# A change to a kernel

A Trainium2 kernel in raw Bass. Each change is traced through the code before it is run; then its result is given, and at the end why.

## The inputs

From the reference program:

~~~python
kernel_name = 'mk_recurrent_d2_jaxref_r8_7eb036'
~~~

The reference program's inputs, by name, type and shape:

~~~text
L0_attn_x: float32 [32, 256, 128]
L0_attn_Wq: float32 [128, 128]
L0_attn_Wk: float32 [128, 128]
L0_attn_Wv: float32 [128, 128]
L0_attn_Wo: float32 [128, 128]
L0_ffn_centroids: float32 [8, 128]
L0_ffn_ln_g: float32 [8, 128]
L0_ffn_ln_b: float32 [8, 128]
L0_ffn_W1: float32 [8, 128, 512]
L0_ffn_b1: float32 [8, 512]
L0_ffn_W2: float32 [8, 512, 128]
L0_ffn_b2: float32 [8, 128]
L1_attn_w_r: float32 [128, 128]
L1_attn_w_k: float32 [128, 128]
L1_attn_w_v: float32 [128, 128]
L1_attn_w_g: float32 [128, 128]
L1_attn_w_o: float32 [128, 128]
L1_attn_time_maa_k: float32 [128]
L1_attn_time_maa_v: float32 [128]
L1_attn_time_maa_r: float32 [128]
L1_attn_time_maa_g: float32 [128]
L1_attn_time_decay: float32 [16]
L1_attn_time_faaaa: float32 [16]
L1_attn_ln_g: float32 [128]
L1_attn_ln_b: float32 [128]
L1_ffn_gate_w: float32 [128, 8]
L1_ffn_gate_b: float32 [8]
L1_ffn_w1: float32 [8, 128, 512]
L1_ffn_b1: float32 [8, 512]
L1_ffn_w2: float32 [8, 512, 128]
L1_ffn_b2: float32 [8, 128]
~~~

## The kernel

This version passes the check below. Parts that the changes do not touch are left out, as marked.

~~~python
from collections import namedtuple
from contextlib import ExitStack
import concourse.bass as bass
from concourse import mybir
ALU = mybir.AluOpType
ACT = mybir.ActivationFunctionType
F32 = mybir.dt.float32
I32 = mybir.dt.int32
U32 = mybir.dt.uint32
AX = mybir.AxisListType
P = 128
B, L, D = 32, 256, 128
TOK = B * L
NT = TOK // P
GT = 4
G = NT // GT
GW = GT * P
E, F = 8, 512
FC = F // P
HEADS, HN = 16, 8
SLOT = 256
HALVES = SLOT // P
CHOICES = (1, 2)
TILES = tuple(TOK * c // SLOT + E - 1 for c in CHOICES)
MAXT = max(TILES)
THR = TOK // SLOT
ROW = D + 2
NO_TOKEN = 2 * TOK
# ... lines 29 to 34 stand in the diff
HUGE = 3.0e38
ENGINES = 5
# ... lines 37 to 40 left out
CREDIT = 2
# ... lines 42 to 44 left out
C_LNB = C_LNG + E
C_CENT = C_LNB + E
# ... lines 47 to 49 left out
class Steps:
    def __init__(self, sem, per=0):
        self.sem, self.per, self.base, self.n = sem, per, 0, 0
    def at(self, i):
        assert self.n in (0, self.per), (self.n, self.per)
        self.base, self.n = i * self.per, 0
    def one(self):
        self.n += 1
        return 1
    def all(self):
        return self.base + self.n
def program(nc, a, out):
    with ExitStack() as ctx:
# ... lines 63 to 66 left out
        X = sb("X", [P, NT, D])
        XN = sb("XN", [P, NT, D])
        S = sb("S", [P, NT, D])
# ... lines 70 to 72 left out
        COLS = sb("COLS", [P, P])
        IDENT = sb("IDENT", [P, P])
# ... lines 75 to 87 left out
        GB = sb("GB", [P, E])
        GWT = sb("GWT", [P, E])
# ... lines 90 to 101 left out
        def carve(space=None, begin=0):
            space = ARENA if space is None else space
            at, words = [begin], space.shape[-1]
# ... lines 105 to 117 left out
        PS = ctx.enter_context(nc.psum_tensor("PS", [P, 8, 512], F32))
        disp = [nc.dram_tensor(f"disp{la}", (FILLS[la] * P * FILL, ROW), F32, kind="Internal").ap() for la in range(2)]
        ybuf = nc.dram_tensor("ybuf", (3 * TOK + P * FILL, D), F32, kind="Internal").ap()
# ... lines 121 to 126 left out
        params_in = sem("params_in")
# ... lines 128 to 140 left out
        x_in = [sem(f"x_in{i}") for i in range(2)]
# ... lines 142 to 145 left out
        LNS = [some(la, "ln_steps var_made sd_made rs_made xn_made xn_kept xn_turned xt_made logits_made lg_kept")
               for la in range(2)]
        w1_made = sem("w1_made")
# ... lines 149 to 153 left out
        got = [sem(f"got{q}") for q in range(YB)]
        FF = [some(la, "turned xf_made h_made "
                       "hid_made y_made dst_steps b2_made par_made y_kept y_out0 y_out1") for la in range(2)]
        CB = [some(la, "u_steps u_made silu_made post_steps x_made") for la in range(2)]
        AT = some("a0", "xs_in0 xs_in1 turned xt_made qkv_made ek_made eq_made v_made phi_steps phi_made "
                        "aug_made masked num_made out_steps out_made o_turned ot_kept s_made s_kept")
        RW = some("a1", "xs_in0 xs_in1 turned xt_made mix_steps mixed kv_proj r_proj g_made k_kept v_kept r_kept "
                        "g_kept kv_made chunk_steps prod_made red_made gn_steps sq_in sq_made "
                        "sd_in sd_made yn_made yt_made ya_made yg_made s_made s_kept pad_zeroed")
        def rounds(eng, first, count, body, ways=2, turns=1):
            with eng.Fori(0, count // (ways * turns)) as it:
                for u in range(ways * turns):
                    q = (first + u) % ways
                    body(it * (ways * turns) + (first + u), q, it * turns + (first + u) // ways)
# ... lines 168 to 173 left out
        def hold(eng, s, value):
            eng.wait_ge(s, value)
            eng.sem_inc(passed, 1)
        def barrier(eng, n):
            eng.drain().then_inc(phase_done, 1)
            eng.wait_ge(phase_done, ENGINES * n)
        def row(arr, g, j):
            return arr[:, bass.ds(g * GT + j, 1), :].rearrange("p a d -> p (a d)")
        def grp(arr, g):
            return arr[:, bass.ds(g * GT, GT), :]
        t1 = carve()
        XN_ST = [t1(GT, D) for _ in range(2)]
# ... lines 186 to 191 stand in the diff
        EXPO = t1(2 * P)
        t2 = carve(S[:].rearrange("p a d -> p (a d)"), NT * D // 2 - 512)
        LG = t2(NT, E)
        RA, RB, RC, RD = [t2(NT, E) for _ in range(4)]
# ... lines 196 to 215 left out
        F_W2 = [t4(FC, D) for _ in range(WB)]
        F_D = [t4(HALVES, ROW) for _ in range(WB)]
        F_C = [t4(HALVES) for _ in range(2)]
        F_X = [t4(SLOT) for _ in range(2)]
        F_H = [t4(FC, SLOT) for _ in range(2)]
# ... lines 221 to 226 stand in the diff
        C_S = [t5(GT, D) for _ in range(2)]
        C_O = [t5(GT, D) for _ in range(2)]
        C_T = [t5(GT, D) for _ in range(2)]
        t6 = carve()
        R_XS = [t6(GT, D) for _ in range(2)]
# ... lines 232 to 250 left out
        def sp_attention_loads(sp, la, dst, sems, turned, src, ahead):
# ... lines 252 to 260 left out
            def both(g, par, use):
                load(g + ahead, (par + ahead) % 2, use)
                stage(g, par, use)
# ... lines 264 to 316 left out
        def pool_store_y(pool, la):
            f = FF[la]
            def store(t, q, use):
                hold(pool, f.y_kept, t + CREDIT + 1)
                for h in range(HALVES):
                    pool.indirect_dma_start(
                        out=ybuf, out_offset=bass.IndirectOffsetOnAxis(ap=DST[:, q, h:h + 1], axis=0),
                        in_=F_Y[q % 2][:, h, :], in_offset=None).then_inc((f.y_out0, f.y_out1)[q % 2], 16)
            tile_rounds(pool, 0, TILES[la], store)
            pool.wait_ge(f.y_out0, 16 * HALVES * ((TILES[la] + 1) // 2))
            pool.wait_ge(f.y_out1, 16 * HALVES * (TILES[la] // 2))
# ... lines 328 to 336 stand in the diff
                hold(pool, CB[1].x_made, g + CREDIT + 1)
                pool.dma_start(out_dram[:, bass.ds(g * GT, GT), :], C_O[par]).then_inc(out_done[par], 16)
            def body(g, q, use):
                second_choice(g, q, use)
                store(g - 2, q % 2)
# ... lines 342 to 344 left out
            rounds(pool, 3, G - YB, body, YB)
            body(G - 1, YB - 1, G // YB - 1)
            for g in (G - 2, G - 1):
# ... lines 348 to 391 stand in the diff
            oh = RA.rearrange("p t e -> p (t e)")
            pe.matmul(PS[:, 4, :], UPPER[:], oh, start=True, stop=True)
            pe.matmul(PS[:, 5, :], ONES[:], oh, start=True, stop=True).then_inc(r.ranks_made, 1)
            pe.wait_ge(ranks_kept, la + 1)
        def pe_linear_attention(pe):
            xs_in = (AT.xs_in0, AT.xs_in1)
            pe.sem_inc(AT.turned, CREDIT)
            pe.sem_inc(AT.s_made, CREDIT)
            def turn(g, par, use):
                pe.wait_ge(xs_in[par], 16 * (use + 1))
                pe.wait_ge(AT.xt_made, g)
                for j in range(GT):
                    last = pe.transpose(PS[:, 0, j * P:(j + 1) * P], A_XS[par][:, j, :], IDENT[:])
                last.then_inc(AT.turned, 1)
            def project(g, par):
                pe.wait_ge(AT.xt_made, g + 1)
# ... lines 408 to 414 left out
            def sums(g, par):
                pe.wait_ge(AT.phi_made, g + 1)
                pe.wait_ge(AT.v_made, g + 1)
                pe.wait_ge(AT.masked, g)
                for s in range(2):
                    for h in range(2):
                        last = pe.matmul(PS[:, 4, s * 256:s * 256 + D + HEADS], A_KF[par][:, 2 * s + h, :],
                                         A_VA[par][:, 2 * s + h, :], start=(h == 0), stop=(h == 1))
                last.then_inc(AT.aug_made, 1)
            def apply(g, par):
                pe.wait_ge(AT.masked, g + 1)
                pe.wait_ge(AT.out_made, g)
                for j in range(GT):
                    last = pe.matmul(A_ND[:, j, 0:D + HEADS], A_QF[par][:, j * P:(j + 1) * P],
                                     A_M[:, j // 2, :], start=True, stop=True)
                last.then_inc(AT.num_made, 1)
# ... lines 431 to 442 left out
            def body(g, par, use, first=False, left=2):
                if left > 0:
                    project(g + 1, 1 - par)
                sums(g, par)
                if not first:
                    turn_back(g - 1)
                if left > 1:
                    turn(g + 2, par, use + 1)
                apply(g, par)
                if not first:
                    final(g - 1)
# ... lines 454 to 464 left out
        def pe_experts(pe, la):
# ... lines 466 to 486 left out
            def result(t, q, use):
                par = q % 2
                pe.wait_ge(f.hid_made, t + CREDIT + 1)
                pe.wait_ge(f.y_kept, t + 1)
                for h in range(HALVES):
                    for c in range(FC):
                        last = pe.matmul(PS[:, 6 + par, h * D:(h + 1) * D], F_H[par][:, c, h * P:(h + 1) * P],
                                         F_W2[q][:, c, :], start=(c == 0), stop=(c == FC - 1))
                last.then_inc(f.y_made, 1)
            def body(t, q, use):
                turn(t + 1, (q + 1) % WB, use + (q + 1) // WB)
                hidden(t, q, use)
                result(t - 1, (q - 1) % WB, use + (q - 1) // WB)
# ... lines 500 to 506 left out
        def pe_recurrence(pe):
# ... lines 508 to 533 left out
            def chunk(g, par, c):
# ... lines 535 to 537 left out
                for h in range(4):
                    kv = KV[par].rearrange("p (h t q) -> p h t q", t=GT, q=64)[:, 4 * c + h, :, :]
                    ps = PS[:, 4 + 2 * (c % 2) + h // 2, (h % 2) * 256:(h % 2 + 1) * 256]
# ... lines 541 to 582 left out
        def all_groups(eng, body):
            body(0, 0, 0, (0, 0, 1, 1))
            body(1, 1, 0, (0, 1, 1, 1))
# ... lines 586 to 593 stand in the diff
                act.wait_ge(s.var_made, i + 1)
                nc.scalar.activation(SM[par][:, 6, cols], SM[par][:, 5, cols], ACT.Sqrt).then_inc(s.sd_made, 1)
            def keep(i, par, use):
                hold(act, s.xn_made, i + 1)
                nc.scalar.activation(grp(XN, use + par * (G // 2)), XN_ST[par], ACT.Copy).then_inc(s.xn_kept, 1)
                act.wait_ge(s.xn_turned, i + CREDIT + 1)
                act.wait_ge(s.logits_made, i + 1)
                nc.scalar.activation(XT_ST[par].rearrange("p a b -> p (a b)"), PS[:, par, :], ACT.Copy
                                     ).then_inc(s.xt_made, 1)
            def second(i, par, use):
                act.wait_ge(nb_made, i - 1)
                for j in range(GT):
                    last = nc.scalar.activation(
# ... lines 607 to 638 stand in the diff
                nc.scalar.activation(A_XT[par].rearrange("p a b -> p (a b)"), PS[:, 0, :], ACT.Copy
                                     ).then_inc(AT.xt_made, 1)
            def exps(g, par):
# ... lines 642 to 644 left out
                nc.scalar.activation(A_VA[par][:, :, 0:D], kv[:, :, 1, :], ACT.Copy).then_inc(AT.v_made, 1)
                nc.scalar.activation(A_E2.rearrange("p a b -> p (a b)"), PS[:, 1, :], ACT.Exp
                                     ).then_inc(AT.eq_made, 1)
            def keep_out(g):
                act.wait_ge(AT.o_turned, g + 1)
                nc.scalar.activation(A_OT, PS[:, 7, :], ACT.Copy).then_inc(AT.ot_kept, 1)
# ... lines 651 to 654 left out
            def body(g, par, use, first=False, left=2):
                if left > 0:
                    exps(g + 1, 1 - par)
                if not first:
                    keep_out(g - 1)
                if left > 1:
                    keep_turned(g + 2, par)
                if not first:
                    keep_s(g - 1)
# ... lines 664 to 673 left out
        def act_experts(act, la, func):
            f = FF[la]
            act.sem_inc(f.hid_made, CREDIT)
            def body(t, q, use):
                par = q % 2
                act.wait_ge(f.h_made, t + CREDIT + 1)
                act.wait_ge(f.par_made, t + 1)
                act.wait_ge(f.y_made, t + 1)
                for c in range(FC):
                    last = nc.scalar.activation(
                        F_H[par][:, c, :], PS[:, 2 + 2 * par + c // 2, (c % 2) * SLOT:(c % 2 + 1) * SLOT],
# ... lines 685 to 692 stand in the diff
                nc.scalar.activation(C_S[par], C_U[par], ACT.Silu).then_inc(b.silu_made, 1)
            rounds(act, 0, G, body)
        def act_recurrence(act):
            def keep_turned(g, par):
                act.wait_ge(RW.turned, g + CREDIT + 1)
                nc.scalar.activation(R_XT[par][:, :, 1:L + 1], PS[:, 0, :].rearrange("p (s t) -> p s t", s=2),
                                     ACT.Copy).then_inc(RW.xt_made, 1)
            def keep_kvr(g, par):
                act.wait_ge(RW.kv_proj, g + 1)
                act.wait_ge(RW.kv_made, g)
                for ps, dst, s in ((1, R_K, RW.k_kept), (2, R_V, RW.v_kept), (3, R_R[par], RW.r_kept)):
                    if ps == 3:
                        act.wait_ge(RW.r_proj, g + 1)
                    nc.scalar.activation(dst.rearrange("p (h t n) -> p t h n", t=GT, n=HN),
                                         PS[:, ps, :].rearrange("p (t h n) -> p t h n", t=GT, n=HN),
                                         ACT.Copy).then_inc(s, 1)
            def gates(g, par, first=False):
# ... lines 710 to 712 left out
                nc.scalar.activation(R_G[par], PS[:, 0, :], ACT.Silu).then_inc(RW.g_kept, 1)
            def squares(g):
                act.wait_ge(RW.sq_in, g + 1)
                nc.scalar.activation(R_SQ, R_YC, ACT.Square).then_inc(RW.sq_made, 1)
# ... lines 717 to 742 left out
            act.sem_inc(RW.s_kept, CREDIT)
# ... lines 744 to 750 left out
            keep_s(G - 2)
            squares(G - 1)
# ... lines 753 to 807 stand in the diff
                    hold(v, s.rs_made, i + 1)
                    hold(v, s.xn_kept, i + 1)
                    hold(v, s.xn_turned, i + 1)
                ins = v.tensor_scalar(XN_ST[par][:, j, :], row(X, use + par * (G // 2), j),
                                      SM[par][:, 0, j:j + 1], SM[par][:, 7, j:j + 1], ALU.subtract, ALU.mult)
                if j == GT - 1:
                    ins.then_inc(s.xn_made, 1)
# ... lines 815 to 822 stand in the diff
                for j in range(GT):
                    if stages[j]:
                        stages[j]()
                    if of_norm and j == 0 and cols.stop == 2 * GT:
                        second_bias(i, par)
                    if of_norm and cols.start == 0:
# ... lines 829 to 862 stand in the diff
            def step(ins):
                ins.then_inc(r.rt_steps, k.one())
                v.wait_ge(r.rt_steps, k.all())
            ie = IE8[:].unsqueeze(1).to_broadcast([P, NT, E])
            wide = lambda ap: ap.unsqueeze(2).to_broadcast([P, NT, E])
            def choose():
# ... lines 869 to 882 left out
                else:
                    v.tensor_tensor(RA, OH[0], OH[1], ALU.add).then_inc(r.onehot_made, 1)
# ... lines 885 to 891 left out
            def keep_ranks():
                v.wait_ge(r.ranks_made, 1)
                v.tensor_copy(RD.rearrange("p t e -> p (t e)"), PS[:, 4, :])
                ins = v.tensor_copy(RB.rearrange("p t e -> p (t e)"), PS[:, 5, :])
# ... lines 896 to 927 left out
        def dve_linear_attention(v):
# ... lines 929 to 931 left out
            choose, _, keep_ranks, running_totals, begins, slots, tiles = dve_route(v, 0)
# ... lines 933 to 963 left out
            def body(g, par, use, final_group=False):
                mask(g)
                if not final_group:
                    phi(g + 1, 1 - par)
                divide(g)
# ... lines 969 to 987 left out
        def dve_experts(v, la):
# ... lines 989 to 992 left out
            def destinations(t, q, use):
# ... lines 994 to 997 left out
                number, first = F_D[q][:, :, D], F_D[q][:, :, D + 1]
# ... lines 999 to 1009 left out
            def inputs(t, q, use):
# ... lines 1011 to 1022 left out
                ps = PS[:, par, 0:SLOT]
# ... lines 1024 to 1035 left out
            def result(t, q, use):
                par = q % 2
                v.wait_ge(f.y_made, t + CREDIT + 1)
# ... lines 1039 to 1042 left out
                ps = PS[:, 6 + par, 0:SLOT].rearrange("p (h d) -> p h d", d=D)
                v.tensor_tensor(F_Y[par], ps, F_B2[par].unsqueeze(1).to_broadcast([P, HALVES, D]), ALU.add
                                ).then_inc(f.y_kept, 1)
            def body(t, q, use):
                e = inputs(t + 1, (q + 1) % WB, use + (q + 1) // WB)
                result(t - 1, (q - 1) % WB, use + (q - 1) // WB)
                out_bias(e, t + 1, (q + 1) % 2)
            for t in range(2):
                out_bias(inputs(t, t, 0), t, t)
# ... lines 1052 to 1081 stand in the diff
                    hold(v, b.x_made, CREDIT + g - 1)
# ... lines 1083 to 1099 stand in the diff
            body(1, 1, 0)
            body(2, 2, 0)
            rounds(v, 3, G - YB, body, YB)
            body(G - 1, YB - 1, G // YB - 1)
            body(G, 0, G // YB, final_group=True)
        def dve_recurrence(v):
# ... lines 1106 to 1110 left out
            v.sem_inc(RW.prod_made, CREDIT)
            def differences(g, par):
                v.wait_ge(RW.xt_made, g + 1)
                v.wait_ge(RW.mixed, g)
                v.tensor_tensor(R_XX.rearrange("p (s t) -> p s t", s=2), R_XT[par][:, :, 0:L],
                                R_XT[par][:, :, 1:L + 1], ALU.subtract).then_inc(RW.mix_steps, 1)
# ... lines 1117 to 1125 left out
            def products(g, par, c):
# ... lines 1127 to 1132 left out
                ps = PS[:, 4 + 2 * (c % 2):6 + 2 * (c % 2), :].rearrange("p b (a n m) -> p (b a) n m", n=HN, m=HN)
# ... lines 1134 to 1136 left out
            def total(g, par, c):
                v.wait_ge(RW.prod_made, 4 * g + c + 1 + CREDIT)
                v.tensor_reduce(R_Y[par][:, c * P:(c + 1) * P].rearrange("p (a m) -> p a m", m=HN),
                                R_P[c % 2].rearrange("p (a n m) -> p a m n", n=HN, m=HN), AX.X, ALU.add
                                ).then_inc(RW.red_made, 1)
# ... lines 1142 to 1157 left out
            def inverses(g):
                v.wait_ge(RW.sd_made, g + 1)
                v.reciprocal(R_SM[:, 3, :], R_SM[:, 2, :]).then_inc(RW.gn_steps, kc.one())
# ... lines 1161 to 1171 left out
            def body(g, par, use, has=(1, 1, 1, 1)):
                before, other = has[1], 1 - par
# ... lines 1174 to 1217 left out
        def _(sp):
            row = lambda n: a[n].rearrange("(o d) -> o d", o=1)
# ... lines 1220 to 1228 left out
            for c, n in ((C_MAA, "time_maa_k"), (C_MAA + 1, "time_maa_v"), (C_MAA + 2, "time_maa_r"),
                         (C_MAA + 3, "time_maa_g"), (C_GNG, "ln_g"), (C_GNB, "ln_b")):
                sp.dma_start(ROWS[c:c + 1, :], row("L1_attn_" + n)).then_inc(cols_in, 16)
            def load_x(i, par, use):
                sp.wait_ge(x_in[par], 16 * use)
                g = use + par * (G // 2)
                sp.dma_start(grp(X, g), x_dram[:, bass.ds(g * GT, GT), :]).then_inc(x_in[par], 16)
            rounds(sp, 2, G - 2, load_x)
            for i, n in enumerate(("w_k", "w_v", "w_r", "w_g", "w_o")):
                sp.dma_start(WNAT[:, i, :], a["L1_attn_" + n]).then_inc(params_in, 16)
            for i, n in enumerate(("Wq", "Wk", "Wv", "Wo")):
                sp.dma_start(WA[:, i, :], a["L0_attn_" + n]).then_inc(params_in, 16)
            sp.dma_start(GWT[:], a["L1_ffn_gate_w"]).then_inc(params_in, 16)
            sp.dma_start(GB[:], row("L1_ffn_gate_b").to_broadcast([P, E])).then_inc(params_in, 16)
            sp.dma_start(TU[:], row("L1_attn_time_faaaa").to_broadcast([P, HEADS])).then_inc(params_in, 16)
# ... lines 1244 to 1250 left out
            barrier(sp, 1)
            sp_attention_loads(sp, 0, A_XS, (AT.xs_in0, AT.xs_in1), AT.turned, XN2, 4)
# ... lines 1253 to 1267 stand in the diff
            def made(ins):
                ins.then_inc(pool_steps, k.one())
                pool.wait_ge(pool_steps, k.all())
# ... lines 1271 to 1307 left out
            barrier(pool, 1)
            pool_send(pool, 0, None)
# ... lines 1310 to 1317 stand in the diff
                    hold(pool, RW.chunk_steps, 4 * g - 4)
                pool.tensor_tensor(
                    KV[par].rearrange("p (a n m) -> p a n m", n=HN, m=HN),
                    R_K.rearrange("p (a n) -> p a n", n=HN).unsqueeze(3).to_broadcast([P, 64, HN, HN]),
# ... lines 1322 to 1330 stand in the diff
            pe.wait_ge(consts_made, 1)
            pe.wait_ge(cols_in, COL_PARAMS)
            pe.transpose(PS[:, 0, 0:P], ROWS, IDENT[:]).then_inc(cols_turned, 1)
            pe.wait_ge(cols_kept, 1)
            pe_norm(pe, 0)
            pe.wait_ge(params_in, PARAMS)
            for i in range(5):
                last = pe.transpose(PS[:, 4 + i // 4, i % 4 * P:(i % 4 + 1) * P], WNAT[:, i, :], IDENT[:])
            last.then_inc(wt_turned, 1)
            barrier(pe, 1)
            pe_linear_attention(pe)
# ... lines 1342 to 1354 stand in the diff
            nc.scalar.activation(LW[:], TD[:], ACT.Exp).then_inc(lw_made, 1)
            act.wait_ge(consts_made, 1)
            act.wait_ge(lw_made, 2)
            for h in range(HEADS):
# ... lines 1359 to 1365 stand in the diff
            nc.scalar.activation(wt[:, GW:5 * D], PS[:, 5, 0:D], ACT.Copy)
            barrier(act, 1)
            act_linear_attention(act)
# ... lines 1369 to 1404 stand in the diff
        'L1_attn_time_maa_r', 'L1_attn_time_maa_g', 'L1_attn_time_decay', 'L1_attn_time_faaaa', 'L1_attn_ln_g',
        'L1_attn_ln_b', 'L1_ffn_gate_w', 'L1_ffn_gate_b', 'L1_ffn_w1', 'L1_ffn_b1', 'L1_ffn_w2', 'L1_ffn_b2']
def kernel(**inputs):
# ... lines 1408 to 1413 left out
    for name in _INS:
        arr = _np.ascontiguousarray(inputs[name])
# ... lines 1416 to 1421 left out
~~~

## The check

Each version is built for the chip and then run in the instruction-level simulator with its race detector on. The run must end, and the outputs must be finite and agree with the reference within bounds. A version can fail by a data race, a semaphore race, a deadlock, NaN or inf, wrong values, a read of memory that it has not written, or a refusal by the build. The simulator fills memory that was never written with NaN and refuses most reads of bytes that still belong to an earlier tile.

## Change 1, to the kernel above

~~~diff
--- before.py
+++ after.py
@@ -29,6 +29,8 @@
 FILL = 16
 FILLS = tuple(-(-t * SLOT // (P * FILL)) for t in TILES)
 YB = 4
+PT, PAIRS = 2 * GT, G // 2
+GOT_BEFORE = (16 * PAIRS // 2,) * 2 + (0,) * 2
 LN_EPS = 1e-5
 DEN_EPS = 1e-6
 GN_EPS = 1e-5 * 64
@@ -186,6 +188,7 @@
         XT_ST = [t1(GT, P) for _ in range(2)]
         ST = [t1(2 * GT, 6) for _ in range(2)]
         SM = [t1(8, 2 * GT) for _ in range(2)]
+        X_COLS, N_COLS, BOTH_COLS = slice(0, GT), slice(GT, 2 * GT), slice(0, 2 * GT)
         EMPTY = S[:].rearrange("p a d -> p (a d)")[:, 0:FILL * ROW]
         ROWS = t1(P)
         WNAT = t1(5, D)
@@ -221,6 +224,13 @@
         F_Y = [t4(HALVES, D) for _ in range(2)]
         F_PAR = [t4(FC + 2) for _ in range(2)]
         F_B2 = [t4(D) for _ in range(2)]
+        t7 = carve()
+        M_Y = [t7(PT, D) for _ in range(2)]
+        M_W = [t7(PT, D) for _ in range(2)]
+        M_N = [t7(PT, D) for _ in range(2)]
+        M_T = [t7(PT, P) for _ in range(2)]
+        M_ST = [t7(PT, 6) for _ in range(2)]
+        M_SM = [t7(8, PT) for _ in range(2)]
         t5 = carve()
         C_Y = [t5(2 * GT, D) for _ in range(YB)]
         C_U = [t5(GT, D) for _ in range(2)]
@@ -328,9 +338,8 @@
         def weight(i, g):
             return WTS[:, i, bass.ds(g * GT, GT)].unsqueeze(2).to_broadcast([P, GT, D])
         def pool_combine(pool):
-            before = 16 * CHOICES[0] * G // YB
             def second_choice(g, q, use):
-                hold(pool, got[q], before + 16 * CHOICES[1] * (use + 1))
+                hold(pool, got[q], GOT_BEFORE[q] + 16 * CHOICES[1] * (use + 1))
                 y = C_Y[q][:, GT:2 * GT, :]
                 pool.tensor_tensor(y, y, weight(1, g), ALU.mult).then_inc(w1_made, 1)
             def store(g, par):
@@ -348,44 +357,72 @@
                 store(g, g % 2)
             for par in range(2):
                 pool.wait_ge(out_done[par], 16 * G // 2)
-        def sp_fetch_y(sp, la):
+        def sp_fetch_y(sp):
             def fetch(g, q, use, first=False):
                 if not first:
-                    hold(sp, CB[la].u_made, g - YB + 1)
-                for i in range(CHOICES[la]):
+                    hold(sp, CB[1].u_made, g - YB + 1)
+                for i in range(CHOICES[1]):
                     rows = ybuf[i * TOK:(i + 1) * TOK, :].rearrange("(n p) d -> p n d", p=P)
                     sp.dma_start(C_Y[q][:, i * GT:(i + 1) * GT, :], rows[:, bass.ds(g * GT, GT), :]
                                  ).then_inc(got[q], 16)
             for g in range(YB):
                 fetch(g, g, 0, True)
             rounds(sp, YB, G - YB, fetch, YB)
+        def sp_fetch_pairs(sp):
+            rows = ybuf[0:TOK, :].rearrange("(n p) d -> p n d", p=P)
+            def fetch(i, par, use, first=False):
+                if not first:
+                    hold(sp, CB[0].u_made, i - 1)
+                sp.dma_start(M_Y[par], rows[:, bass.ds(i * PT, PT), :]).then_inc(got[par], 16)
+            for i in range(2):
+                fetch(i, i, 0, True)
+            rounds(sp, 2, PAIRS - 2, fetch)
+        def pair(arr, i):
+            return arr[:, bass.ds(i * PT, PT), :]
+        def pool_merge(pool):
+            def add(i, par, use):
+                hold(pool, got[par], 16 * (use + 1))
+                if not (isinstance(i, int) and i < 2):
+                    hold(pool, CB[0].x_made, i - 1)
+                pool.tensor_tensor(M_W[par], M_Y[par], pair(XN, i), ALU.add).then_inc(CB[0].u_made, 1)
+            def result(i, par):
+                hold(pool, CB[0].post_steps, i + 1)
+                pool.tensor_tensor(pair(X, i), pair(X, i), M_W[par], ALU.add).then_inc(CB[0].x_made, 1)
+            def body(i, par, use):
+                add(i, par, use)
+                result(i - 1, 1 - par)
+            add(0, 0, 0)
+            rounds(pool, 1, PAIRS - 2, body)
+            body(PAIRS - 1, 1, PAIRS // 2 - 1)
+            result(PAIRS - 1, 1)
         def pe_norm(pe, la):
             s = LNS[la]
-            router = COLS[:, C_CENT:C_CENT + E] if la == 0 else GWT[:]
+            router = GWT[:] if la else COLS[:, C_CENT:C_CENT + E]
+            norm, turned, n = (M_N, M_T, PT) if la else (XN_ST, XT_ST, GT)
+            steps, banks = NT // n, n // GT
             pe.sem_inc(s.xn_turned, CREDIT)
             pe.sem_inc(s.logits_made, CREDIT)
             def turn(i, par):
                 pe.wait_ge(s.xn_made, i + 1)
                 pe.wait_ge(s.xt_made, i + 1)
-                for j in range(GT):
-                    last = pe.transpose(PS[:, par, j * P:(j + 1) * P], XN_ST[par][:, j, :], IDENT[:])
+                for j in range(n):
+                    last = pe.transpose(PS[:, banks * par + j // GT, j % GT * P:(j % GT + 1) * P],
+                                        norm[par][:, j, :], IDENT[:])
                 last.then_inc(s.xn_turned, 1)
             def logits(i, par):
                 pe.wait_ge(s.xt_made, i + CREDIT + 1)
                 pe.wait_ge(s.lg_kept, i + 1)
-                for j in range(GT):
-                    last = pe.matmul(PS[:, 2 + par, j * E:(j + 1) * E], XT_ST[par][:, j, :], router,
+                for j in range(n):
+                    last = pe.matmul(PS[:, 4 + par, j * E:(j + 1) * E], turned[par][:, j, :], router,
                                      start=True, stop=True)
                 last.then_inc(s.logits_made, 1)
             def body(i, par, use):
                 turn(i, par)
                 logits(i - 1, 1 - par)
             turn(0, 0)
-            body(1, 1, 0)
-            body(2, 0, 1)
-            rounds(pe, 3, G - 4, body, turns=2)
-            body(G - 1, 1, G // 2 - 1)
-            logits(G - 1, 1)
+            rounds(pe, 1, steps - 2, body)
+            body(steps - 1, 1, steps // 2 - 1)
+            logits(steps - 1, 1)
         def pe_ranks(pe, la):
             r = RT[la]
             pe.wait_ge(r.onehot_made, 1)
@@ -586,8 +623,8 @@
             rounds(eng, 2, G - 4, body, turns=2)
             body(G - 2, (G - 2) % 2, (G - 2) // 2, (1, 1, 1, 0))
             body(G - 1, (G - 1) % 2, (G - 1) // 2, (1, 1, 0, 0))
-        def act_norm(act, la):
-            s = LNS[la]
+        def act_norm(act):
+            s = LNS[0]
             act.sem_inc(s.xn_kept, CREDIT)
             act.sem_inc(s.xt_made, CREDIT)
             def root(i, par, cols):
@@ -607,32 +644,54 @@
                         row(XN2, use - 1 + par * (G // 2), j), row(XN, use - 1 + par * (G // 2), j), ACT.Identity,
                         bias=SM[par][:, 4, GT + j:GT + j + 1], scale=SM[par][:, 7, GT + j:GT + j + 1])
                 last.then_inc(xn2_kept, 1)
-            norm_steps(act, la, root, keep, second)
-        def norm_steps(eng, la, first_half, second_half, second_norm):
-            end = G if la else G + 2
-            x_cols, n_cols, all_cols = slice(0, GT), slice(GT, 2 * GT), slice(0, 2 * GT)
-            mid = x_cols if la else all_cols
             def body(i, par, use):
-                first_half(i, par, mid)
-                if la == 0:
-                    second_norm(i - 1, 1 - par, use + par - 1)
-                second_half(i - 1, 1 - par, use + par - 1)
-            first_half(0, 0, x_cols)
-            first_half(1, 1, x_cols)
-            second_half(0, 0, 0)
-            first_half(2, 0, mid)
-            second_half(1, 1, 0)
-            rounds(eng, 3, G - 4, body, turns=2)
+                root(i, par, BOTH_COLS)
+                second(i - 1, 1 - par, use + par - 1)
+                keep(i - 1, 1 - par, use + par - 1)
+            root(0, 0, X_COLS)
+            root(1, 1, X_COLS)
+            keep(0, 0, 0)
+            root(2, 0, BOTH_COLS)
+            keep(1, 1, 0)
+            rounds(act, 3, G - 4, body, turns=2)
             body(G - 1, 1, G // 2 - 1)
-            if la == 0:
-                first_half(G, 0, n_cols)
-            if la == 0:
-                second_norm(G - 1, 1, G // 2 - 1)
-            second_half(G - 1, 1, G // 2 - 1)
-            if la == 0:
-                first_half(G + 1, 1, n_cols)
-                second_norm(G, 0, G // 2)
-                second_norm(G + 1, 1, G // 2)
+            root(G, 0, N_COLS)
+            second(G - 1, 1, G // 2 - 1)
+            keep(G - 1, 1, G // 2 - 1)
+            root(G + 1, 1, N_COLS)
+            second(G, 0, G // 2)
+            second(G + 1, 1, G // 2)
+        def act_merge(act):
+            b, s = CB[0], LNS[1]
+            act.sem_inc(s.xn_kept, CREDIT)
+            act.sem_inc(s.xt_made, CREDIT)
+            def silu(i, par):
+                act.wait_ge(b.u_made, i + 1)
+                nc.scalar.activation(M_W[par], M_W[par], ACT.Silu).then_inc(b.silu_made, 1)
+            def root(i, par):
+                act.wait_ge(s.var_made, i + 1)
+                nc.scalar.activation(M_SM[par][:, 6, :], M_SM[par][:, 5, :], ACT.Sqrt).then_inc(s.sd_made, 1)
+            def keep(i, par):
+                hold(act, s.xn_made, i + 1)
+                nc.scalar.activation(pair(XN, i), M_N[par], ACT.Copy).then_inc(s.xn_kept, 1)
+                act.wait_ge(s.xn_turned, i + CREDIT + 1)
+                act.wait_ge(s.logits_made, i + 1)
+                nc.scalar.activation(M_T[par].rearrange("p (b a) c -> p b (a c)", b=2),
+                                     PS[:, 2 * par:2 * par + 2, :], ACT.Copy).then_inc(s.xt_made, 1)
+            def body(i, par, use):
+                silu(i, par)
+                keep(i - 3, 1 - par)
+                root(i - 1, 1 - par)
+            silu(0, 0)
+            for i in (1, 2):
+                silu(i, i % 2)
+                root(i - 1, (i - 1) % 2)
+            rounds(act, 3, PAIRS - 4, body)
+            body(PAIRS - 1, 1, PAIRS // 2 - 1)
+            keep(PAIRS - 3, 1)
+            root(PAIRS - 1, 1)
+            keep(PAIRS - 2, 0)
+            keep(PAIRS - 1, 1)
         def act_linear_attention(act):
             def keep_turned(g, par):
                 act.wait_ge(AT.turned, g + CREDIT + 1)
@@ -685,8 +744,8 @@
                         func, bias=F_PAR[par][:, c:c + 1])
                 last.then_inc(f.hid_made, 1)
             tile_rounds(act, 0, TILES[la], body)
-        def act_combine(act, la):
-            b = CB[la]
+        def act_combine(act):
+            b = CB[1]
             def body(g, par, use):
                 act.wait_ge(b.u_made, g + 1)
                 act.wait_ge(b.x_made, g + 1)
@@ -753,55 +812,50 @@
             roots(G - 1)
             affine(G - 1)
             keep_s(G - 1)
-        def dve_norm(v, la):
-            s = LNS[la]
+        def variance_stages(v, s, k, st, sm):
+            def sums():
+                v.wait_ge(s.ln_steps, k.all())
+                v.tensor_tensor(sm[:, 0, :], st[:, :, 1], st[:, :, 4], ALU.add).then_inc(s.ln_steps, k.one())
+                v.tensor_tensor(sm[:, 1, :], st[:, :, 1], st[:, :, 4], ALU.subtract)
+                v.tensor_tensor(sm[:, 2, :], st[:, :, 2], st[:, :, 5], ALU.add).then_inc(s.ln_steps, k.one())
+            def squares():
+                v.wait_ge(s.ln_steps, k.all())
+                v.scalar_tensor_tensor(out=sm[:, 3, :], in0=sm[:, 1, :], scalar=D / 4.0, in1=sm[:, 1, :],
+                                       op0=ALU.mult, op1=ALU.mult).then_inc(s.ln_steps, k.one())
+                v.tensor_scalar(sm[:, 0, :], sm[:, 0, :], 0.5, None, ALU.mult).then_inc(s.ln_steps, k.one())
+            def both():
+                v.wait_ge(s.ln_steps, k.all())
+                v.tensor_tensor(sm[:, 4, :], sm[:, 2, :], sm[:, 3, :], ALU.add).then_inc(s.ln_steps, k.one())
+            def variance():
+                v.wait_ge(s.ln_steps, k.all())
+                v.tensor_scalar(sm[:, 5, :], sm[:, 4, :], 1.0 / D, LN_EPS, ALU.mult, ALU.add
+                                ).then_inc(s.var_made, 1)
+            return sums, squares, both, variance
+        def dve_norm(v):
+            s = LNS[0]
             k = Steps(s.ln_steps, 6)
             v.sem_inc(s.lg_kept, CREDIT)
-            def stats(i, par, cols):
+            def moments(i, par, use, cols):
                 k.at(i)
-                has_x, has_n = cols.start == 0, cols.stop == 2 * GT
-                use = (i - par) // 2 if isinstance(i, int) else uses[0]
-                g = use + par * (G // 2)
                 if not (isinstance(i, int) and i < 2):
                     hold(v, s.xn_made, i - 1)
-                if has_x:
-                    if la == 0:
-                        v.wait_ge(x_in[par], 16 * (use + 1))
+                if cols.start == 0:
+                    v.wait_ge(x_in[par], 16 * (use + 1))
                     for j in range(GT):
-                        last = v.bn_stats(ST[par][:, j, :], row(X, g, j))
-                if has_n:
+                        last = v.bn_stats(ST[par][:, j, :], row(X, use + par * (G // 2), j))
+                if cols.stop == 2 * GT:
                     for j in range(GT):
                         last = v.bn_stats(ST[par][:, GT + j, :], XN_ST[par][:, j, :])
                 last.then_inc(s.ln_steps, k.one())
-                if la == 0 and not (isinstance(i, int) and i < 4):
+                if not (isinstance(i, int) and i < 4):
                     hold(v, xn2_kept, i - 3)
-            def chain(i, par, cols):
-                st, sm = ST[par][:, cols, :], SM[par][:, :, cols]
-                def sums():
-                    v.wait_ge(s.ln_steps, k.all())
-                    v.tensor_tensor(sm[:, 0, :], st[:, :, 1], st[:, :, 4], ALU.add).then_inc(s.ln_steps, k.one())
-                    v.tensor_tensor(sm[:, 1, :], st[:, :, 1], st[:, :, 4], ALU.subtract)
-                    v.tensor_tensor(sm[:, 2, :], st[:, :, 2], st[:, :, 5], ALU.add).then_inc(s.ln_steps, k.one())
-                def squares():
-                    v.wait_ge(s.ln_steps, k.all())
-                    v.scalar_tensor_tensor(out=sm[:, 3, :], in0=sm[:, 1, :], scalar=D / 4.0, in1=sm[:, 1, :],
-                                           op0=ALU.mult, op1=ALU.mult).then_inc(s.ln_steps, k.one())
-                    v.tensor_scalar(sm[:, 0, :], sm[:, 0, :], 0.5, None, ALU.mult).then_inc(s.ln_steps, k.one())
-                def both():
-                    v.wait_ge(s.ln_steps, k.all())
-                    v.tensor_tensor(sm[:, 4, :], sm[:, 2, :], sm[:, 3, :], ALU.add).then_inc(s.ln_steps, k.one())
-                def variance():
-                    v.wait_ge(s.ln_steps, k.all())
-                    v.tensor_scalar(sm[:, 5, :], sm[:, 4, :], 1.0 / D, LN_EPS, ALU.mult, ALU.add
-                                    ).then_inc(s.var_made, 1)
-                return sums, squares, both, variance
             def inverses(i, par, cols):
                 v.wait_ge(s.sd_made, i + 1)
                 v.reciprocal(SM[par][:, 7, cols], SM[par][:, 6, cols]).then_inc(s.rs_made, 1)
             def second_bias(i, par):
                 hold(v, s.rs_made, i + 1)
-                v.scalar_tensor_tensor(out=SM[par][:, 4, n_cols], in0=SM[par][:, 0, n_cols], scalar=-1.0,
-                                       in1=SM[par][:, 7, n_cols], op0=ALU.mult, op1=ALU.mult
+                v.scalar_tensor_tensor(out=SM[par][:, 4, N_COLS], in0=SM[par][:, 0, N_COLS], scalar=-1.0,
+                                       in1=SM[par][:, 7, N_COLS], op0=ALU.mult, op1=ALU.mult
                                        ).then_inc(nb_made, 1)
             def apply(i, par, use, j):
                 if j == 0:
@@ -815,8 +869,9 @@
             def step(of_stats=None, of_norm=None):
                 stages = (None,) * GT
                 if of_stats:
-                    stats(of_stats[0], of_stats[1], of_stats[3])
-                    stages = chain(of_stats[0], of_stats[1], of_stats[3])
+                    i, par, use, cols = of_stats
+                    moments(i, par, use, cols)
+                    stages = variance_stages(v, s, k, ST[par][:, cols, :], SM[par][:, :, cols])
                 if of_norm:
                     i, par, use, cols = of_norm
                     inverses(i, par, cols)
@@ -829,34 +884,79 @@
                         apply(i, par, use, j)
             def logits(i, par, use):
                 hold(v, s.logits_made, i + CREDIT + 1)
-                ps = PS[:, 2 + par, 0:GT * E].rearrange("p (t e) -> p t e", e=E)
-                dst = grp(LG, use + par * (G // 2))
-                if la == 0:
-                    v.tensor_copy(dst, ps).then_inc(s.lg_kept, 1)
-                else:
-                    v.tensor_tensor(dst, ps, GB[:].unsqueeze(1).to_broadcast([P, GT, E]), ALU.add
-                                    ).then_inc(s.lg_kept, 1)
-            x_cols, n_cols = slice(0, GT), slice(GT, 2 * GT)
-            mid = x_cols if la else slice(0, 2 * GT)
-            uses = [None]
+                v.tensor_copy(grp(LG, use + par * (G // 2)),
+                              PS[:, 4 + par, 0:GT * E].rearrange("p (t e) -> p t e", e=E)).then_inc(s.lg_kept, 1)
             def body(i, par, use):
-                uses[0] = use
-                step((i, par, use, mid), (i - 1, 1 - par, use + par - 1, mid))
+                step((i, par, use, BOTH_COLS), (i - 1, 1 - par, use + par - 1, BOTH_COLS))
                 logits(i - 3, 1 - par, use + par - 2)
             half = G // 2
-            step((0, 0, 0, x_cols))
-            step((1, 1, 0, x_cols), (0, 0, 0, x_cols))
-            step((2, 0, 1, mid), (1, 1, 0, x_cols))
+            step((0, 0, 0, X_COLS))
+            step((1, 1, 0, X_COLS), (0, 0, 0, X_COLS))
+            step((2, 0, 1, BOTH_COLS), (1, 1, 0, X_COLS))
             rounds(v, 3, G - 4, body, turns=2)
             body(G - 1, 1, half - 1)
-            if la == 0:
-                step((G, 0, half, n_cols), (G - 1, 1, half - 1, mid))
-                step((G + 1, 1, half, n_cols), (G, 0, half, n_cols))
-                step(None, (G + 1, 1, half, n_cols))
-            else:
-                step(None, (G - 1, 1, half - 1, mid))
+            step((G, 0, half, N_COLS), (G - 1, 1, half - 1, BOTH_COLS))
+            step((G + 1, 1, half, N_COLS), (G, 0, half, N_COLS))
+            step(None, (G + 1, 1, half, N_COLS))
             for i in (G - 3, G - 2, G - 1):
                 logits(i, i % 2, i // 2)
+        def dve_merge(v):
+            b, s = CB[0], LNS[1]
+            k = Steps(s.ln_steps, 6)
+            v.sem_inc(s.lg_kept, CREDIT)
+            def gated(i, par):
+                hold(v, b.silu_made, i + 1)
+                v.tensor_tensor(M_W[par], M_W[par], pair(S, i), ALU.mult).then_inc(b.post_steps, 1)
+            def moments(i, par):
+                k.at(i)
+                if not (isinstance(i, int) and i < 2):
+                    hold(v, s.xn_made, i - 1)
+                hold(v, b.x_made, i + 1)
+                for j in range(PT):
+                    last = v.bn_stats(M_ST[par][:, j, :], row(X, 2 * i, j))
+                last.then_inc(s.ln_steps, k.one())
+            def inverses(i, par):
+                v.wait_ge(s.sd_made, i + 1)
+                v.reciprocal(M_SM[par][:, 7, :], M_SM[par][:, 6, :]).then_inc(s.rs_made, 1)
+            def apply(i, par, j):
+                if j == 0:
+                    hold(v, s.rs_made, i + 1)
+                    hold(v, s.xn_kept, i + 1)
+                    hold(v, s.xn_turned, i + 1)
+                ins = v.tensor_scalar(M_N[par][:, j, :], row(X, 2 * i, j), M_SM[par][:, 0, j:j + 1],
+                                      M_SM[par][:, 7, j:j + 1], ALU.subtract, ALU.mult)
+                if j == PT - 1:
+                    ins.then_inc(s.xn_made, 1)
+            def logits(i, par):
+                hold(v, s.logits_made, i + CREDIT + 1)
+                v.tensor_tensor(pair(LG, i), PS[:, 4 + par, 0:PT * E].rearrange("p (t e) -> p t e", e=E),
+                                GB[:].unsqueeze(1).to_broadcast([P, PT, E]), ALU.add).then_inc(s.lg_kept, 1)
+            def body(i, par, use, has=(1, 1, 1, 1)):
+                other = 1 - par
+                stages = (None,) * 4
+                if has[0]:
+                    gated(i, par)
+                if has[1]:
+                    moments(i - 1, other)
+                    stages = variance_stages(v, s, k, M_ST[other], M_SM[other])
+                if has[2]:
+                    inverses(i - 2, par)
+                for j in range(4):
+                    if stages[j]:
+                        stages[j]()
+                    if has[2]:
+                        apply(i - 2, par, 2 * j)
+                        apply(i - 2, par, 2 * j + 1)
+                if has[3]:
+                    logits(i - 3, other)
+            body(0, 0, 0, (1, 0, 0, 0))
+            body(1, 1, 0, (1, 1, 0, 0))
+            body(2, 0, 1, (1, 1, 1, 0))
+            rounds(v, 3, PAIRS - 4, body)
+            body(PAIRS - 1, 1, PAIRS // 2 - 1)
+            body(PAIRS, 0, 0, (0, 1, 1, 1))
+            body(PAIRS + 1, 1, 0, (0, 0, 1, 1))
+            logits(PAIRS - 1, 1)
         def dve_route(v, la):
             c, r = CHOICES[la], RT[la]
             k = Steps(r.rt_steps)
@@ -1052,30 +1152,21 @@
             tile_rounds(v, 1, n - 1, body)
             for t in (n - 2, n - 1):
                 result(t, t % WB, t // WB)
-        def dve_combine(v, la):
-            b, c = CB[la], CHOICES[la]
-            ku = Steps(b.u_steps, 1 if la else 0)
+        def dve_combine(v):
+            b = CB[1]
+            ku = Steps(b.u_steps, 1)
             v.sem_inc(b.x_made, CREDIT)
-            dst = lambda g, par: grp(X, g) if la == 0 else C_O[par]
-            before = 16 * CHOICES[0] * G // YB if la else 0
             def first_choice(g, q, use):
                 ku.at(g)
-                v.wait_ge(got[q], before + 16 * c * (use + 1))
+                v.wait_ge(got[q], GOT_BEFORE[q] + 16 * CHOICES[1] * (use + 1))
                 if not (isinstance(g, int) and g < 2):
                     hold(v, b.silu_made, g - 1)
                 v.tensor_tensor(C_U[q % 2], C_Y[q][:, 0:GT, :], weight(0, g), ALU.mult
                                 ).then_inc(b.u_steps, ku.one())
-            def total(g, q, use):
-                if la == 0:
-                    v.wait_ge(got[q], 16 * c * (use + 1))
-                    if not (isinstance(g, int) and g < 2):
-                        hold(v, b.silu_made, g - 1)
-                    v.tensor_tensor(C_U[q % 2], C_Y[q][:, 0:GT, :], grp(XN, g), ALU.add).then_inc(b.u_made, 1)
-                else:
-                    v.wait_ge(b.u_steps, ku.all())
-                    v.wait_ge(w1_made, g + 1)
-                    v.tensor_tensor(C_U[q % 2], C_U[q % 2], C_Y[q][:, GT:2 * GT, :], ALU.add
-                                    ).then_inc(b.u_made, 1)
+            def total(g, q):
+                v.wait_ge(b.u_steps, ku.all())
+                v.wait_ge(w1_made, g + 1)
+                v.tensor_tensor(C_U[q % 2], C_U[q % 2], C_Y[q][:, GT:2 * GT, :], ALU.add).then_inc(b.u_made, 1)
             def gated(g, par):
                 hold(v, b.silu_made, g + 1)
                 if not (isinstance(g, int) and g < 2):
@@ -1083,17 +1174,17 @@
                 v.tensor_tensor(C_T[par], C_S[par], grp(S, g), ALU.mult).then_inc(b.post_steps, 1)
             def result(g, q, use):
                 par = q % 2
-                if la == 1 and not (isinstance(g, int) and g < 2):
+                if not (isinstance(g, int) and g < 2):
                     v.wait_ge(out_done[par], 16 * (2 * use + q // 2))
                 hold(v, b.post_steps, g + 1)
-                v.tensor_tensor(dst(g, par), C_T[par], grp(X, g), ALU.add).then_inc(b.x_made, 1)
+                v.tensor_tensor(C_O[par], C_T[par], grp(X, g), ALU.add).then_inc(b.x_made, 1)
             def body(g, q, use, first=False, final_group=False):
-                if la and not final_group:
+                if not final_group:
                     first_choice(g, q, use)
                 if not first:
                     gated(g - 1, (q - 1) % 2)
                 if not final_group:
-                    total(g, q, use)
+                    total(g, q)
                 if not first:
                     result(g - 1, (q - 1) % YB, use + (q - 1) // YB)
             body(0, 0, 0, first=True)
@@ -1253,15 +1344,14 @@
             barrier(sp, 2)
             sp_experts(sp, 0)
             barrier(sp, 3)
-            sp_fetch_y(sp, 0)
+            sp_fetch_pairs(sp)
             barrier(sp, 4)
+            sp_attention_loads(sp, 1, R_XS, (RW.xs_in0, RW.xs_in1), RW.turned, XN, 2)
             barrier(sp, 5)
-            sp_attention_loads(sp, 1, R_XS, (RW.xs_in0, RW.xs_in1), RW.turned, XN, 2)
-            barrier(sp, 6)
             load_b2(sp, 1)
             sp_experts(sp, 1)
-            barrier(sp, 7)
-            sp_fetch_y(sp, 1)
+            barrier(sp, 6)
+            sp_fetch_y(sp)
         @block.gpsimd
         def _(pool):
             k = Steps(pool_steps)
@@ -1310,8 +1400,8 @@
             barrier(pool, 2)
             pool_store_y(pool, 0)
             barrier(pool, 3)
+            pool_merge(pool)
             barrier(pool, 4)
-            barrier(pool, 5)
             def kv_products(g, par, first):
                 hold(pool, RW.v_kept, g + 1)
                 if not first:
@@ -1322,9 +1412,9 @@
                     R_V.rearrange("p (a m) -> p a m", m=HN).unsqueeze(2).to_broadcast([P, 64, HN, HN]),
                     ALU.mult).then_inc(RW.kv_made, 1)
             pool_send(pool, 1, kv_products)
+            barrier(pool, 5)
+            pool_store_y(pool, 1)
             barrier(pool, 6)
-            pool_store_y(pool, 1)
-            barrier(pool, 7)
             pool_combine(pool)
         @block.tensor
         def _(pe):
@@ -1342,13 +1432,12 @@
             barrier(pe, 2)
             pe_experts(pe, 0)
             barrier(pe, 3)
+            pe_norm(pe, 1)
             barrier(pe, 4)
-            pe_norm(pe, 1)
+            pe_recurrence(pe)
             barrier(pe, 5)
-            pe_recurrence(pe)
+            pe_experts(pe, 1)
             barrier(pe, 6)
-            pe_experts(pe, 1)
-            barrier(pe, 7)
         @block.scalar
         def _(act):
             act.wait_ge(td_in, 16)
@@ -1359,7 +1448,7 @@
                 nc.scalar.activation(TOEP[:, h, :], EXPO, ACT.Exp, scale=LW[:, h:h + 1]).then_inc(exp_made, 1)
             act.wait_ge(cols_turned, 1)
             nc.scalar.activation(COLS[:], PS[:, 0, 0:P], ACT.Copy).then_inc(cols_kept, 1)
-            act_norm(act, 0)
+            act_norm(act)
             act.wait_ge(wt_turned, 1)
             wt = WT[:].rearrange("p a b -> p (a b)")
             nc.scalar.activation(wt[:, 0:GW], PS[:, 4, :], ACT.Copy)
@@ -1369,36 +1458,32 @@
             barrier(act, 2)
             act_experts(act, 0, ACT.Relu)
             barrier(act, 3)
-            act_combine(act, 0)
+            act_merge(act)
             barrier(act, 4)
-            act_norm(act, 1)
+            act_recurrence(act)
             barrier(act, 5)
-            act_recurrence(act)
+            act_experts(act, 1, ACT.Gelu)
             barrier(act, 6)
-            act_experts(act, 1, ACT.Gelu)
-            barrier(act, 7)
-            act_combine(act, 1)
+            act_combine(act)
         @block.vector
         def _(v):
             v.memset(ROWS, 0.0).then_inc(rows_zeroed, 1)
             v.memset(EMPTY, 0.0).then_inc(rows_zeroed, 1)
             v.wait_ge(lw_made, 1)
             v.tensor_scalar(LW[:], LW[:], 1.0e4, -1.0, ALU.min, ALU.mult).then_inc(lw_made, 1)
-            dve_norm(v, 0)
+            dve_norm(v)
             barrier(v, 1)
             dve_linear_attention(v)
             barrier(v, 2)
             dve_experts(v, 0)
             barrier(v, 3)
-            dve_combine(v, 0)
+            dve_merge(v)
             barrier(v, 4)
-            dve_norm(v, 1)
+            dve_recurrence(v)
             barrier(v, 5)
-            dve_recurrence(v)
+            dve_experts(v, 1)
             barrier(v, 6)
-            dve_experts(v, 1)
-            barrier(v, 7)
-            dve_combine(v, 1)
+            dve_combine(v)
 _INS = ['L0_attn_x', 'L0_attn_Wq', 'L0_attn_Wk', 'L0_attn_Wv', 'L0_attn_Wo', 'L0_ffn_centroids', 'L0_ffn_ln_g',
         'L0_ffn_ln_b', 'L0_ffn_W1', 'L0_ffn_b1', 'L0_ffn_W2', 'L0_ffn_b2', 'L1_attn_w_r', 'L1_attn_w_k',
         'L1_attn_w_v', 'L1_attn_w_g', 'L1_attn_w_o', 'L1_attn_time_maa_k', 'L1_attn_time_maa_v',
~~~

### Trace

1. Hunks in diff order.
 - Constants: PT=8, PAIRS=8, GOT_BEFORE=(64,64,0,0).
 - Column slices become shared names. New ARENA carve t7: M_Y, M_W, M_N, M_T, M_ST, M_SM.
 - `pool_combine` takes its base from GOT_BEFORE. `sp_fetch_y` serves layer 1 only. New `sp_fetch_pairs` and `pool_merge` touch got[0..1], CB[0], X and XN.
 - `pe_norm`: layer 1 turns into banks 0 to 3. Logits move from bank 2+par to 4+par in both layers. The loop peeling changes.
 - `act_norm` becomes layer 0 only, with `norm_steps` folded in. New `act_merge`. `act_combine` becomes layer 1 only.
 - `dve_norm` becomes layer 0 only and reads bank 4+par. `variance_stages` is hoisted. New `dve_merge` reads S and writes LG.
 - `dve_combine` becomes layer 1 only. Each engine goes from seven barriers to six.

2. Space and names. t7 takes 4 x 2048 + 96 + 128 = 8416 words, against 8192 for t5. The ARENA size is in left-out lines, so no total can be formed; growth over t5 is 896 bytes. M_Y is written by the fetch, M_W by `add`, M_N by `apply`, M_T by `keep`, M_ST by `bn_stats`, and M_SM rows 0 to 7 in order, each before its first read.

3. Does `got` still count correctly? Fetches i=0..7 give four DMAs of 16 to each of got[0] and got[1], ending at 64. `add(0,0,0)` waits 16, `add(2,0,1)` waits 32, `body(7,1,3)` waits 64. Layer 1 waits 64+32(use+1) on q=0,1 and 32(use+1) on q=2,3. The next fetch on one parity holds `u_made` at i-1, so `add(i-2)` has already consumed the previous count. No two DMAs in flight share a semaphore; this closes.

4. Merge handoffs. `add(i)` holds `x_made` at i-1, so `result(i-2)` has released M_W[par]. The path is `u_made` to `silu`, `silu_made` to `gated`, `post_steps` to `result`, `x_made` to `moments`. GpSimd reads and writes SBUF only, each core on its own partitions. `keep(i)` overwrites `pair(XN, i)` only after `xn_made`, which descends from `add(i)`; no race there.

5. Does `logits` in `dve_merge` overwrite S before `gated` reads it? LG begins at word 8192/2-512 = 3584 of S, which is tiles 28 to 31, inside pair 3. The first LG write is `logits(0)`, at the end of body 3. `gated(3)`, on the same Vector queue, opens that body, and the `ln_steps` waits on later Vector instructions stand between. Pairs 4 to 7 start at word 4096, beyond LG. Closed.

6. Merge schedule. `rounds(v, 3, 4, body)` gives i=3..6, then 7, 8, 9. Body 7 needs silu(7), x_made 7, root(5) and keep(3). Scalar reaches silu(7), root(5) and keep(3) in its bodies 6 and 7. Body 8 runs moments(7), apply(6), logits(5). PE turn(6) needs apply(6), issued before logits(5), and keep(5) needs apply(5) from body 7. Scalar root(7) follows keep(5) and needs the variance of body 8. Nothing waits in a cycle. `ln_steps` per pair: 1+2+2+1=6, as declared.

7. Layer 1 PSUM in the merge. turn(i) uses banks 2par and 2par+1 and waits `xt_made` at i+1; with CREDIT 2 this means keep(i-2) is done. logits(i) uses 4+par and waits `lg_kept` at i+1, so Vector's logits(i-2) is done. PT*E=64 columns fit one bank, and barriers separate this phase from its neighbours.

8. Layer 0 after the bank move. steps=16, `rounds(pe, 1, 14, body)` covers i=1..14, then 15, then `logits(15)`. Inside the loop the same two-deep guard holds. What else touches banks 4 and 5 in this phase? After `pe_norm(pe, 0)` the tensor block has only `pe.wait_ge(params_in, PARAMS)` and then `last = pe.transpose(PS[:, 4 + i // 4, i % 4 * P:(i % 4 + 1) * P], WNAT[:, i, :], IDENT[:])`. For i=0..3 this fills bank 4 columns 0..511; for i=4 it fills bank 5 columns 0..127.

9. Are the last logits read out by then? The last PE `logits(15)` waits `lg_kept` at 16. With CREDIT 2 that is 14 Vector copies, namely 0..13. Copy 14 reads `PS[:, 4, 0:32]` and copy 15 reads `PS[:, 5, 0:32]`. Nothing on PE waits for `lg_kept` 17 or 18: `params_in` is raised by the loads, and `barrier(pe, 1)` comes after the transposes. Before the change the logits sat in banks 2 and 3, apart from the weight transposes; now they share them.

10. Could another wait order them indirectly? PE's other waits in the tail are `xn_made` and `xt_made` for group 15. Vector issues copies 13, 14 and 15 after the second-norm steps G and G+1, so copy 14 follows copy 13 and cannot precede the `lg_kept` 16 that PE waits for. PE's logits(15) then starts alongside copy 14, and the transpose into bank 4 follows with no Vector dependency. Copy 15 waits only for logits(15) to finish, while the transposes proceed. The Trainium skill's PSUM page says two engines on one bank and quadrant at once raise a collision, and readers get wrong data; here even the bytes (columns 0..31) coincide. `wt_turned` guards Scalar's reads only.

11. Remaining hunks. Layer 1 combine keeps its credits and waits; `silu_made`, `out_done` and `u_steps` match their former la=1 branches. All five blocks shown have six barriers. `act_norm` keeps the layer 0 order.

12. Weighing. The merge itself traces cleanly. The moved logits bank leaves copies 14 and 15 in Vector unordered against the WNAT transposes into banks 4 and 5, on every schedule as far as ordering goes. Wrong routing values may follow, yet the race detector should report the unordered PSUM write and read first, in the first phase. The forecast is a data race.

Verdict before the run: it fails with a data race (chance of passing: 4 in 100).

### Result

The version failed with a data race.

~~~text
PsumBankConflict: PSUM bank conflict (core 0): PE WRITE(PS) and the earlier DVE READ(PS) both use PSUM bank 4, partitions 0-31, and nothing orders them: the earlier instruction is DVE instruction #370 and engine PE is only synchronized with DVE instructions through #369.
Prior Instruction I-5362 : DVE TensorCopy out=[dt.float32@S_set+3808:[[8192, 128], [1, 32]]] in=[dt.float32@PS_set+2048:[[4096, 128], [1, 32]]]  update:S[lg_kept_0]++1
Current Instruction I-2008 :  PE Matmult wait:S[params_in]>=192 out=[dt.float32@PS_set+2048:[[4096, 128], [1, 128]]] in=[dt.float32@IDENT_set:[[128, 128], [1, 128]], dt.float32@ARENA_set+2400:[[11012, 128], [1, 128]]] start_tensor_calc=True stop_tensor_calc=True is_transpose=True tile_size=(128, 128) tile_position=(0, 0) 
~~~

## Trying a fix

Step 9 found it. Copy 14 is DVE #370, updating `lg_kept_0` and reading bank 4; PE knows DVE only through #369 when its WNAT transpose writes that bank. PE needs `lg_kept` at 18; that one wait also covers copy 15 and bank 5.

~~~diff
--- before.py
+++ after.py
@@ -1424,4 +1424,5 @@
             pe.wait_ge(cols_kept, 1)
             pe_norm(pe, 0)
+            pe.wait_ge(LNS[0].lg_kept, G + CREDIT)
             pe.wait_ge(params_in, PARAMS)
             for i in range(5):
~~~

`lg_kept` ends at 2 + 16 = 18, so both final copies finish before any weight transpose. Vector needs `logits(15)`, already issued, and Scalar's `root(G + 1)`, issued before its `wt_turned` wait, so no cycle forms. Layer 1 has a barrier after its logits. The arena row of 11012 words in the message holds the 8416 of t7. The main risk is a fault in the merge phase that this early stop hid. Chance of passing: 88 in 100.

The patched version passed the check.

The run confirms that the wait at 18 orders both last copies before the weight transposes, and that the check finds nothing further in the merge; the patched version was not run on a chip. It cures the fault and keeps the change. It gives up overlap: the four bank 4 transposes need only 17 yet also wait for copy 15. Moving the transposes and Scalar's two reads to banks 6 and 7, unused by the printed norm code, is another place to mend.

## Why change 1 failed

The deciding rule is on the Trainium skill's PSUM page: two engines that access one bank and quadrant must be kept apart in time. By that page an overlap on a chip raises `PSUM_COLLISION` and corrupts the read. Whether the two overlap there depends on timing. Before the change the transposes used these same banks without such a wait, and the logits in banks 2 and 3 kept them apart.

The trace in hindsight. The forecast was right. Steps 8 to 10 decided it, and they hold.

One sentence of step 3 is too wide: "No two DMAs in flight share a semaphore" holds for the merge, but in `sp_fetch_y` the two DMAs of one fetch both raise `got[q]`. That is harmless, because each wait asks for the full 32 of that fetch. Recounted: t7 is 8416 words against 8192, `got` ends at 64 for layer 0, `ln_steps` adds to 6 per pair, and the PE loop covers i=1..14.

Step 2 left the arena open because its size is in left-out lines; the printed row of 11012 words settles it. The passing run finds no fault in the merge handoffs of steps 3 to 7 under the simulator.

To carry over. When a change moves a PSUM output to another bank, list every other user of that bank in the same barrier phase. For the code that follows a credit-based loop, count how many of the last reads its final wait really covers.
